# A change to a kernel

A Trainium2 kernel in Tile for eight cores. Each change is traced through the code before it is run; then its result is given, and at the end why.

## The inputs

From the reference program:

~~~python
kernel_name = 'mk_seq_postln_d1_jaxref_r4_3b8f8a'
~~~

The reference program's inputs, by name, type and shape, before any split over the cores:

~~~text
L0_attn_hidden_states: bfloat16 [8, 512, 512]
L0_attn_in_proj_w: bfloat16 [2048, 512]
L0_attn_conv_w: bfloat16 [1024, 4]
L0_attn_conv_b: bfloat16 [1024]
L0_attn_x_proj_w: bfloat16 [64, 1024]
L0_attn_dt_proj_w: bfloat16 [1024, 32]
L0_attn_dt_proj_b: bfloat16 [1024]
L0_attn_A_log: bfloat16 [1024, 16]
L0_attn_D: bfloat16 [1024]
L0_attn_out_proj_w: bfloat16 [512, 1024]
L0_ffn_gate_w: bfloat16 [8, 512]
L0_ffn_expert_w: bfloat16 [8, 512, 512]
L0_ffn_expert_b: bfloat16 [8, 512]
~~~

## The kernel

This version passes the check below.

~~~python
from concourse import mybir
import concourse.bass as bass
F32 = mybir.dt.float32
BF = mybir.dt.bfloat16
FH = mybir.dt.float16
AF = mybir.ActivationFunctionType
ALU = mybir.AluOpType
AX = ("core_a", "core_b", "hbm")
T = 128
NCH = 4
M = 8
NS = 16
NG = NCH * M * 4
def input_shard_spec():
    return {
        "L0_attn_hidden_states": (AX, None, None),
        "L0_ffn_expert_w": (AX, None, None),
        "L0_attn_out_proj_w": (None, AX),
    }
def kernel(tc, ins, outs):
    nc = tc.nc
    PS = bass.MemoryType.PSUM
    g = {k.split("_", 2)[2] if k.startswith("L0_attn") or k.startswith("L0_ffn") else k: v for k, v in ins.items()}
    hid, w_in, conv_w, conv_b = g["hidden_states"], g["in_proj_w"], g["conv_w"], g["conv_b"]
    w_x, w_dt, b_dt, A_log, D_, w_o = g["x_proj_w"], g["dt_proj_w"], g["dt_proj_b"], g["A_log"], g["D"], g["out_proj_w"]
    gate_w, ew, eb = g["gate_w"], g["expert_w"], g["expert_b"]
    out = outs[0]
    groups = [list(range(8))]
    from contextlib import ExitStack
    with ExitStack() as st:
        pool = lambda name, bufs, **k: st.enter_context(tc.tile_pool(name=name, bufs=bufs, **k))
        cst = pool("cst", 1)
        stg = pool("stg", 2)
        wk = pool("wk", 2)
        wk1 = pool("wk1", 1)
        wk3 = pool("wk3", 3)
        dr = pool("dr", 2, space=bass.MemoryType.DRAM)
        pA = pool("pA", 2, space=PS)
        pB = pool("pB", 2, space=PS)
        pY = pool("pY", 1, space=PS)
        pM = pool("pM", 3, space=PS)
        st.enter_context(tc.manual_schedule(engines=None))
        x_sb = cst.tile([128, NCH, 512], BF, name="x_sb")
        ident = cst.tile([128, 128], BF, name="ident")
        identh = cst.tile([128, 128], FH, name="identh")
        ones = cst.tile([128, T], BF, name="ones")
        cw16 = cst.tile([128, M, 5], BF, name="cw16")
        cw = cst.tile([128, M, 5], F32, name="cw")
        smallw = wk.tile([128, 2048], BF, name="h")
        xpn = smallw[:, 0:1024]
        dtn = smallw[:, 1024:2048].rearrange("p (m k) -> p m k", m=M)
        al = cst.tile([128, M, NS], BF, name="al")
        A32 = cst.tile([128, M, NS], F32, name="A32")
        D16 = cst.tile([128, M], BF, name="D16")
        gwn = wk.tile([128, 512], BF, name="te")
        ebp = cst.tile([128, 512], BF, name="ebp")
        bias1 = cst.tile([128, 1], F32, name="bias1")
        g16 = cst.tile([128, 128], BF, name="g16")
        wT = cst.tile([128, 4, 2048], BF, name="wT")
        wall = cst.tile([128, 8, 5, 512], BF, name="wall")
        Dw = cst.tile([128, M, 5, 128], BF, name="Dw")
        DA = cst.tile([128, M, NS, 128], BF, name="DA")
        DD = cst.tile([128, M, 128], BF, name="DD")
        xpT = cst.tile([128, M, 128], BF, name="xpT")
        dtT = cst.tile([128, 1024], BF, name="dtT")
        gwT = cst.tile([128, 4, 128], BF, name="gwT")
        hl = cst.tile([128, M, NS], BF, name="hl")
        NDA = 6
        dAb = [cst.tile([128, 4, T], F32, name=f"dA{i}") for i in range(NDA)]
        py4 = pY.tile([128, 4, T], F32, name="py4")
        wxs = stg.tile([128, 8, 512], BF, name="stg")
        wzs = stg.tile([128, 8, 512], BF, name="stg")
        nc.sync.dma_start(out=x_sb[:, 0, :], in_=hid[0, 0:128, :])
        for i in range(2):
            nc.sync.dma_start(out=wxs[:, 4 * i:4 * i + 4, :], in_=w_in[512 * i:512 * i + 512, :].rearrange("(m p) k -> p m k", p=128))
        nc.scalar.dma_start(out=cw16[:, :, 0:4], in_=conv_w[:, :].rearrange("(m p) k -> p m k", p=128))
        nc.scalar.dma_start(out=cw16[:, :, 4:5], in_=conv_b[:].rearrange("(m p o) -> p m o", p=128, o=1))
        nc.scalar.dma_start(out=al[:], in_=A_log[:, :].rearrange("(m p) n -> p m n", p=128))
        nc.gpsimd.memset(ident[:], 1.0)
        nc.gpsimd.affine_select(out=ident[:], in_=ident[:], pattern=[[-1, 128]], compare_op=ALU.is_equal, fill=0.0, base=0, channel_multiplier=1)
        nc.gpsimd.memset(smallw[:], 0.0)
        nc.gpsimd.memset(bias1[:], 1.0)
        nc.gpsimd.affine_select(out=bias1[:], in_=bias1[:], pattern=[[0, 1]], compare_op=ALU.is_equal, fill=0.0, base=-32, channel_multiplier=1)
        nc.gpsimd.memset(gwn[:], 0.0)
        nc.gpsimd.memset(ones[:], 1.0)
        nc.gpsimd.tensor_copy(identh[:], ident[:])
        for i in range(NDA):
            nc.gpsimd.memset(dAb[i][:, :, 0:1], 0.0)
        nc.scalar.dma_start(out=xpn[0:32, :], in_=w_x[0:32, :])
        nc.scalar.dma_start(out=xpn[64:80, :], in_=w_x[48:64, :])
        nc.scalar.dma_start(out=xpn[96:112, :], in_=w_x[32:48, :])
        nc.scalar.dma_start(out=dtn[:, :, 0:32], in_=w_dt[:, :].rearrange("(m p) k -> p m k", p=128))
        nc.scalar.dma_start(out=dtn[:, :, 32:33], in_=b_dt[:].rearrange("(m p o) -> p m o", p=128, o=1))
        nc.sync.dma_start(out=D16[:], in_=D_[:].rearrange("(m p) -> p m", p=128))
        for i in range(2):
            nc.sync.dma_start(out=wzs[:, 4 * i:4 * i + 4, :], in_=w_in[1024 + 512 * i:1536 + 512 * i, :].rearrange("(m p) k -> p m k", p=128))
        nc.sync.dma_start(out=x_sb[:, 1:4, :], in_=hid[0, 128:512, :].rearrange("(c p) k -> p c k", p=128))
        nc.sync.dma_start(out=gwn[0:8, :], in_=gate_w[:, :])
        alt = [0]
        def pmt(dt=F32, shape=(4, 128)):
            if wide[0]:
                alt[0] = (alt[0] + 1) % 7
                p, nm = [(pM, "pm"), (pA, "pa"), (pM, "pm"), (pB, "pb"), (pM, "pm"), (pA, "pa"), (pB, "pb")][alt[0]]
                return p.tile([128, *shape], dt, name=nm)
            return pM.tile([128, *shape], dt, name="pm")
        wide = [True]
        def acopy(d, s):
            nc.scalar.copy(d, s)
        def vcopy(d, s):
            nc.vector.tensor_copy(d, s)
        def transpose4(dst, srcs, ev, dt=BF):
            p = pmt(dt)
            for j, s in enumerate(srcs):
                nc.tensor.transpose(p[:, j, :], s, (ident if dt == BF else identh)[:])
            ev(dst, p[:])
        def load_exp_ln():
            nc.scalar.add_instruction(mybir.InstLoadActFuncSet(name=nc.get_next_instruction_name(), act_func_set_id=6, engine=mybir.EngineType.Activation))
        def prep_w(half, m, ev):
            src = wzs if half else wxs
            mm = half * 8 + m
            transpose4(wT[:, :, mm * 128:(mm + 1) * 128], [src[:, m, kt * 128:(kt + 1) * 128] for kt in range(4)], ev)
        def prep_Dw(hf):
            for m in range(hf * 4, hf * 4 + 4):
                for k in range(5):
                    nc.vector.tensor_scalar(out=Dw[:, m, k, :], in0=ident[:], scalar1=cw[:, m, k:k + 1], scalar2=None, op0=ALU.mult)
        def prep_xpT(hf, ev):
            transpose4(xpT[:, hf * 4:hf * 4 + 4, :], [xpn[:, (hf * 4 + j) * 128:(hf * 4 + j + 1) * 128] for j in range(4)], ev)
        def prep_dtT(hf, ev):
            transpose4(dtT[:, hf * 512:(hf + 1) * 512].rearrange("p (j d) -> p j d", j=4), [dtn[:, hf * 4 + j, :] for j in range(4)], ev)
        def prep_DA_v(m):
            for n in range(NS):
                nc.vector.tensor_scalar(out=DA[:, m, n, :], in0=ident[:], scalar1=A32[:, m, n:n + 1], scalar2=None, op0=ALU.mult)
        def prep_DA_p(m):
            nc.gpsimd.tensor_tensor(out=DA[:, m], in0=ident[:].unsqueeze(1).to_broadcast([128, NS, 128]),
                                    in1=A32[:, m].unsqueeze(2).to_broadcast([128, NS, 128]), op=ALU.mult)
        def prep_DD():
            nc.gpsimd.tensor_tensor(out=DD[:], in0=ident[:].unsqueeze(1).to_broadcast([128, M, 128]),
                                    in1=D16[:].unsqueeze(2).to_broadcast([128, M, 128]), op=ALU.mult)
        own = {}
        def own_load():
            own["n"] = stg.tile([128, 8, 512], BF, name="stg")
            nc.sync.dma_start(out=own["n"][:, 0:4, :], in_=ew[0].rearrange("(a p) k -> p a k", p=128))
            nc.sync.dma_start(out=own["n"][:, 4, :].rearrange("p (a k) -> p a k", a=4), in_=w_o[:, :].rearrange("(a p) k -> p a k", p=128))
            nc.sync.dma_start(out=ebp[0:8, :], in_=eb[:, :])
            own["t"] = stg.tile([128, 8, 512], BF, name="stg")
        def own_T(i):
            n, t = own["n"], own["t"]
            if i < 4:
                srcs = [n[:, a, i * 128:(i + 1) * 128] for a in range(4)]
            else:
                srcs = [n[:, 4, a * 128:(a + 1) * 128] for a in range(4)]
            transpose4(t[:, i, :].rearrange("p (a o) -> p a o", a=4), srcs, acopy)
        def own_send():
            with tc.collective(replica_groups=groups, shared_outs=[wall[:]], sems=1) as cc:
                (recv,) = cc.sems
                inc = cc.remote_dma_broadcast_einops(wall[:], own["t"][:, 0:5, :], remote_sem=recv, repeat="R p a f -> S p R a f")
                cc.wait_inc(recv, inc, acquire=[wall[:]])
        def prep_gate():
            transpose4(gwT[:], [gwn[:, kt * 128:(kt + 1) * 128] for kt in range(4)], acopy)
        S = [dict() for _ in range(NCH)]
        def pro_xT(c):
            s = S[c]
            s["xT"] = wk1.tile([128, 4, T], BF, name="xT")
            transpose4(s["xT"][:], [x_sb[:, c, kt * 128:(kt + 1) * 128] for kt in range(4)], acopy)
            s["xin"] = wk.tile([128, M, 3 + T], FH, name="xin")
            if c == 0:
                nc.gpsimd.memset(s["xin"][:, :, 0:3], 0.0)
            else:
                nc.gpsimd.tensor_copy(s["xin"][:, :, 0:3], S[c - 1]["xin"][:, :, T:T + 3])
        def mm_w(c, p, j, m):
            for kt in range(4):
                nc.tensor.matmul(p[:, j, :], wT[:, kt, m * 128:(m + 1) * 128], S[c]["xT"][:, kt, :], start=(kt == 0), stop=(kt == 3))
        def pro_in(c, i, ev=acopy):
            s = S[c]
            if i % 2 == 0:
                s["pin"] = pmt()
            p = s["pin"]
            for j in (2 * (i % 2), 2 * (i % 2) + 1):
                mm_w(c, p, j, (i // 2) * 4 + j)
            if i % 2:
                hf = i // 2
                ev(s["xin"][:, hf * 4:hf * 4 + 4, 3:3 + T], p[:])
        def pro_conv(c, i):
            s = S[c]
            if i % 2 == 0:
                s["pc", i // 2] = pmt()
            p = s["pc", i // 2]
            for j in (2 * (i % 2), 2 * (i % 2) + 1):
                m = (i // 2) * 4 + j
                for k in range(4):
                    nc.tensor.matmul(p[:, j, :], Dw[:, m, k, :], s["xin"][:, m, k:k + T], start=(k == 0), stop=False)
                nc.tensor.matmul(p[:, j, :], Dw[:, m, 4, :], ones[:], start=False, stop=True)
        def pro_z(c, i):
            s = S[c]
            if i % 2 == 0:
                s["pz", i // 2] = pmt()
            for j in (2 * (i % 2), 2 * (i % 2) + 1):
                mm_w(c, s["pz", i // 2], j, 8 + (i // 2) * 4 + j)
            if i == 0:
                s["sz"] = wk.tile([128, M, T], FH, name="sz")
            if i % 2:
                hf = i // 2
                acopy(s["sz"][:, hf * 4:hf * 4 + 4, :], s["pz", hf][:])
        def silu_x(c, hf):
            s = S[c]
            if hf == 0:
                s["xc"] = wk.tile([128, M, T], FH, name="xc")
            nc.scalar.activation(s["xc"][:, hf * 4:hf * 4 + 4, :], s["pc", hf][:], AF.Silu)
        def silu_z(c):
            sz = S[c]["sz"]
            nc.scalar.activation(sz[:], sz[:], AF.Silu)
        def pro_silu(c):
            silu_x(c, 0)
            silu_x(c, 1)
            silu_z(c)
            load_exp_ln()
        def pro_xp(c):
            s = S[c]
            xc = s["xc"]
            p = pmt(F32, (512,))
            for m in range(M):
                nc.tensor.matmul(p[:, 0:T], xpT[:, m, :], xc[:, m, :], start=(m == 0), stop=(m == M - 1))
            for m in range(M):
                nc.tensor.matmul(p[:, T:T + NS], xc[:, m, :], xpT[:, m, 96:112], start=(m == 0), stop=(m == M - 1))
            s["dtC"] = wk.tile([128, T], BF, name="dtC")
            nc.scalar.activation(s["dtC"][:], p[:, 0:T], AF.Identity, bias=bias1[:])
            s["BT"] = wk.tile([128, NS], F32, name="BT")
            nc.scalar.copy(s["BT"][:], p[:, T:T + NS])
            cd = dr.tile([NS, T], BF, name="cd")
            nc.sync.dma_start(out=cd[:], in_=s["dtC"][64:80, :])
            s["Cb"] = wk.tile([128, NS, T], BF, name="Cb")
            nc.sync.dma_start(out=s["Cb"][:], in_=cd[:].partition_broadcast(128))
        def pro_Bd(c, q):
            s = S[c]
            if q == 0:
                s["Bd"] = wk.tile([128, NS, T], BF, name="Bd")
            if c == 0:
                for n in range(4 * q, 4 * q + 4):
                    nc.vector.tensor_scalar(out=s["Bd"][:, n, :], in0=ident[:], scalar1=s["BT"][:, n:n + 1], scalar2=None, op0=ALU.mult)
            else:
                nc.gpsimd.tensor_tensor(out=s["Bd"][:, 4 * q:4 * q + 4, :], in0=ident[:].unsqueeze(1).to_broadcast([128, 4, 128]),
                                        in1=s["BT"][:, 4 * q:4 * q + 4].unsqueeze(2).to_broadcast([128, 4, 128]), op=ALU.mult)
        def pro_dt(c, hf):
            s = S[c]
            if hf == 0:
                s["dl"] = wk.tile([128, M, T], BF, name="dl")
            p = pmt()
            for j in range(4):
                m = hf * 4 + j
                nc.tensor.matmul(p[:, j, :], dtT[:, m * 128:(m + 1) * 128], s["dtC"][:], start=True, stop=True)
            a = wk.tile([128, 4, T], F32, name="spa")
            nc.scalar.activation(a[:], p[:], AF.Abs)
            nc.scalar.activation(a[:], a[:], AF.Exp, scale=-1.0)
            nc.scalar.activation(a[:], a[:], AF.Ln, bias=1.0)
            s["spp", hf] = (p, a)
        def pro_sp(c, hf):
            s = S[c]
            p, a = s["spp", hf]
            sl = slice(hf * 4, hf * 4 + 4)
            nc.vector.scalar_tensor_tensor(out=s["dl"][:, sl, :], in0=p[:], scalar=0.0, in1=a[:], op0=ALU.max, op1=ALU.add)
            u = wk.tile([128, 4, T], BF, name="u")
            nc.vector.tensor_tensor(out=u[:], in0=s["dl"][:, sl, :], in1=s["xc"][:, sl, :], op=ALU.mult)
            s["u", hf] = u
        def pro_u(c, hf):
            s = S[c]
            if hf == 0:
                s["uT"] = wk.tile([128, 1024], BF, name="uT")
            transpose4(s["uT"][:, hf * 512:(hf + 1) * 512].rearrange("p (j d) -> p j d", j=4), [s["u", hf][:, j, :] for j in range(4)], acopy)
        def pro_da0(c):
            s = S[c]
            e = wk1.tile([128, M, NS], F32, name="e0")
            nc.gpsimd.tensor_tensor(out=e[:], in0=A32[:], in1=s["dl"][:, :, 0:1].to_broadcast([128, M, NS]), op=ALU.mult)
            s["da0"] = wk1.tile([128, M, NS], F32, name="da0")
            nc.scalar.activation(s["da0"][:], e[:], AF.Exp)
        gt = {}
        def g_pa(G):
            c, m, q = G // 32, (G // 4) % 8, G % 4
            s = S[c]
            pa = pA.tile([128, 4, T], F32, name="pa")
            for j in range(4):
                nc.tensor.matmul(pa[:, j, :], DA[:, m, 4 * q + j, :], s["dl"][:, m, :], start=True, stop=True)
            s["pa", m, q] = pa
        def g_exp(G):
            c, m, q = G // 32, (G // 4) % 8, G % 4
            dA = dAb[G % NDA]
            nc.scalar.activation(dA[:, :, 1:], S[c]["pa", m, q][:, :, 1:], AF.Exp)
        def g_pb(G):
            c, m, q = G // 32, (G // 4) % 8, G % 4
            s = S[c]
            pb = pB.tile([128, 4, T], F32, name="pb")
            nc.tensor.matmul(pb[:].rearrange("p a t -> p (a t)"), s["uT"][:, m * 128:(m + 1) * 128],
                             s["Bd"][:, 4 * q:4 * q + 4, :].rearrange("p a t -> p (a t)"), start=True, stop=(c == 0))
            if c > 0:
                nc.tensor.matmul(pb[:, :, 0], ident[:], gt[c, m][:, 4 * q:4 * q + 4], start=False, stop=True)
            s["pb", m, q] = pb
        def g_gt(c, m):
            if 0 < c < NCH:
                gt[c, m] = wk.tile([128, NS], BF, name="gt")
                nc.gpsimd.tensor_tensor(out=gt[c, m][:], in0=S[c]["da0"][:, m, :], in1=hl[:, m, :], op=ALU.mult)
        def g_scan(G):
            c, m, q = G // 32, (G // 4) % 8, G % 4
            s = S[c]
            if q == 0:
                s["h", m] = wk.tile([128, NS, T], BF, name="h")
            nc.vector.tensor_tensor_scan(s["h", m][:, 4 * q:4 * q + 4, :].rearrange("p a t -> p (a t)"),
                                         dAb[G % NDA][:].rearrange("p a t -> p (a t)"), s["pb", m, q][:].rearrange("p a t -> p (a t)"),
                                         0.0, ALU.mult, ALU.add)
        def g_prod(G):
            c, m, q = G // 32, (G // 4) % 8, G % 4
            s = S[c]
            h = s["h", m]
            pr = wk3.tile([128, 8, T], BF, name="pr")
            k = 4 * (q - 1)
            nc.gpsimd.tensor_tensor(out=pr[:], in0=h[:, k:k + 8, :], in1=s["Cb"][:, k:k + 8, :], op=ALU.mult)
            s["pr", m, q] = pr
            if q == 3 and c + 1 < NCH:
                nc.gpsimd.tensor_copy(hl[:, m, :], h[:, :, T - 1])
        def g_py(G, half):
            c, m, q = G // 32, (G // 4) % 8, G % 4
            s = S[c]
            py = py4[:, m % 4, :]
            if q == 1 and half == 0:
                nc.tensor.matmul(py, DD[:, m, :], s["xc"][:, m, :], start=True, stop=False)
            for j in range(4 * half, 4 * half + 4):
                nc.tensor.matmul(py, ident[:], s["pr", m, q][:, j, :], start=False, stop=(q == 3 and j == 7))
        def g_gate(c, m):
            s = S[c]
            if m == 0:
                s["yg"] = wk1.tile([128, M, T], BF, name="yg")
            nc.vector.tensor_tensor(out=s["yg"][:, m, :], in0=py4[:, m % 4, :], in1=s["sz"][:, m, :], op=ALU.mult)
        def ln_stats(src, eps=1e-5):
            st6 = wk.tile([128, 6], F32, name="st6")
            mv = wk.tile([128, 2], F32, name="mv")
            rs = wk.tile([128, 2], F32, name="rs")
            ve = wk.tile([128, 2], F32, name="ve")
            nc.vector.bn_stats(st6[:], src)
            nc.vector.bn_aggr(mv[:], st6[:])
            nc.vector.tensor_scalar(out=ve[:, 0:1], in0=mv[:, 1:2], scalar1=eps, scalar2=None, op0=ALU.add)
            nc.vector.tensor_scalar(out=ve[:, 1:2], in0=mv[:, 0:1], scalar1=-1.0, scalar2=None, op0=ALU.mult)
            nc.scalar.activation(rs[:, 0:1], ve[:, 0:1], AF.Ln)
            nc.scalar.activation(rs[:, 0:1], rs[:, 0:1], AF.Exp, scale=-0.5)
            nc.scalar.activation(rs[:, 1:2], ve[:, 1:2], AF.Copy, scale=rs[:, 0:1])
            return rs
        def ln_apply(dst, src, rs):
            nc.scalar.activation(dst, src, AF.Identity, bias=rs[:, 1:2], scale=rs[:, 0:1])
        def epi_out(c, i):
            s = S[c]
            if i == 0:
                s["po"] = pmt(F32, (512,))
                nc.tensor.matmul(s["po"][:], ident[:], x_sb[:, c, :], start=True, stop=False)
            for m in ((0, 1), (2, 3, 4), (5, 6, 7))[i]:
                nc.tensor.matmul(s["po"][:], s["yg"][:, m, :], wall[:, m, 4, :], start=False, stop=(m == M - 1))
        def epi_ln1(c):
            s = S[c]
            s["rs1"] = ln_stats(s["po"][:])
            s["x1"] = wk1.tile([128, 512], FH, name="x1")
            ln_apply(s["x1"][:], s["po"][:], s["rs1"])
        def epi_x1T(c):
            s = S[c]
            s["x1T"] = wk1.tile([128, 4, T], FH, name="x1T")
            transpose4(s["x1T"][:], [s["x1"][:, kt * 128:(kt + 1) * 128] for kt in range(4)], acopy, FH)
        def epi_gate1(c):
            s = S[c]
            p = pmt(F32, (512,))
            for kt in range(4):
                nc.tensor.matmul(p[:, 0:8], s["x1T"][:, kt, :], gwT[:, kt, 0:8], start=(kt == 0), stop=(kt == 3))
            lg = wk1.tile([128, 8], F32, name="lg")
            nc.vector.tensor_copy(lg[:], p[:, 0:8])
            t8 = wk1.tile([128, 8], F32, name="t8")
            nc.vector.max(t8[:], lg[:])
            nm = wk1.tile([128, 1], F32, name="nm")
            nc.vector.tensor_scalar(out=nm[:], in0=t8[:, 0:1], scalar1=-1.0, scalar2=None, op0=ALU.mult)
            e8 = wk1.tile([128, 8], F32, name="e8")
            nc.scalar.activation(e8[:], lg[:], AF.Exp, bias=nm[:])
            s["gate"] = (lg, t8, e8)
        def epi_gate2(c):
            s = S[c]
            lg, t8, e8 = s["gate"]
            ge = wk.tile([128, 8], F32, name="ge")
            sm = wk.tile([128, 1], F32, name="sm")
            nc.vector.scalar_tensor_tensor(out=ge[:], in0=lg[:], scalar=t8[:, 1:2], in1=e8[:], op0=ALU.is_ge, op1=ALU.mult, accum_out=sm[:])
            nc.vector.reciprocal(sm[:], sm[:])
            nc.vector.tensor_scalar(out=ge[:], in0=ge[:], scalar1=sm[:], scalar2=None, op0=ALU.mult)
            s["ge"] = ge
            nc.vector.tensor_copy(g16[:, 0:8], ge[:])
        def epi_gate3(c):
            s = S[c]
            pt = pmt(BF)
            nc.tensor.transpose(pt[:, 0, :], g16[:], ident[:])
            s["gT"] = wk1.tile([128, 128], BF, name="gT")
            nc.scalar.copy(s["gT"][:], pt[:, 0, :])
        def epi_moe_mm(c, e):
            s = S[c]
            p = pmt(F32, (512,))
            for kt in range(4):
                nc.tensor.matmul(p[:], s["x1T"][:, kt, :], wall[:, e, kt, :], start=(kt == 0), stop=(kt == 3))
            s["pe", e] = p
        def epi_moe_ev(c, e):
            s = S[c]
            te = wk.tile([128, 512], BF, name="te")
            nc.scalar.activation(te[:], s["pe", e][:], AF.Copy, scale=s["ge"][:, e:e + 1])
            s["te", e] = te
        def epi_moe_pf(c):
            s = S[c]
            s["pf"] = pmt(F32, (512,))
            nc.tensor.matmul(s["pf"][:], identh[:], s["x1"][:], start=True, stop=False)
            nc.tensor.matmul(s["pf"][:], s["gT"][:], ebp[:], start=False, stop=False)
        def epi_moe_acc(c, e):
            s = S[c]
            nc.tensor.matmul(s["pf"][:], ident[:], s["te", e][:], start=False, stop=(e == 7))
        def epi_fin(c):
            s = S[c]
            rs = ln_stats(s["pf"][:])
            s["res"] = wk1.tile([128, 512], BF, name="res")
            ln_apply(s["res"][:], s["pf"][:], rs)
        def epi_send(c):
            s = S[c]
            ev = stg.tile([128, 8, 512], BF, name="stg")
            with tc.collective(replica_groups=groups, shared_outs=[ev[:]], sems=1) as cc:
                (recv,) = cc.sems
                inc = cc.remote_dma_broadcast_einops(ev[:], s["res"][:], remote_sem=recv, repeat="R p f -> S p R f")
                cc.wait_inc(recv, inc, acquire=[ev[:]])
            s["ev"] = ev
        def epi_store(c):
            nc.sync.dma_start(out=out[:, c * 128:(c + 1) * 128, :].rearrange("r p f -> p r f"), in_=S[c]["ev"][:])
        def U(cost, gap, f, *a):
            return (cost, gap, lambda: f(*a))
        def pro_phase1(c):
            L = [U(264, 0, pro_xT, c)]
            L += [U(528, 1 if i == 0 else 0, pro_in, c, i) for i in range(4)]
            L += [U(528, 0, pro_z, c, i) for i in range(4)]
            L += [U(660, 0, pro_conv, c, i) for i in range(4)]
            return L
        def pro_phase2(c):
            A = [U(1100, 1, pro_xp, c), U(264, 1, pro_dt, c, 0), U(0, 1, pro_sp, c, 0), U(264, 0, pro_dt, c, 1), U(0, 1, pro_sp, c, 1), U(0, 0, pro_da0, c)]
            B = [U(0, 0, pro_Bd, c, 0), U(264, 1, pro_u, c, 0), U(0, 0, pro_Bd, c, 1), U(264, 0, pro_u, c, 1), U(0, 0, pro_Bd, c, 2), U(0, 0, pro_Bd, c, 3)]
            return A, B
        def weave(A, B):
            out_ = []
            na, nb = len(A), len(B)
            ib = 0
            for ia, a in enumerate(A):
                out_.append(a)
                while ib * na < (ia + 1) * nb and ib < nb:
                    out_.append(B[ib])
                    ib += 1
            return out_ + B[ib:]
        def moe_units(c):
            L = []
            for e in range(8):
                L.append(U(1060, 0, epi_moe_mm, c, e))
                L.append(U(0, 0, epi_moe_ev, c, e))
                if e == 0:
                    L.append(U(530, 0, epi_moe_pf, c))
                else:
                    L.append(U(264, 0, epi_moe_acc, c, e - 1))
            L.append(U(264, 1, epi_moe_acc, c, 7))
            L.append(U(0, 0, epi_fin, c))
            return L
        def bg_list(c):
            if c == 0:
                L = []
                for m in range(8):
                    L.append(U(264, 0, prep_w, 1, m, acopy))
                L += [U(528, 1 if i == 0 else 0, pro_z, 0, i) for i in range(4)]
                L.append(U(0, "hole3", lambda: [silu_z(0), load_exp_ln()]))
                L.append(U(0, 0, own_load))
                L += pro_phase1(1)
                L.append(U(0, "hole4", pro_silu, 1))
                A, B = pro_phase2(1)
                L += A + weave(B, [U(264, 0, own_T, i) for i in range(5)] + [U(264, 0, prep_gate)])
                L.append(U(0, 0, own_send))
                return L
            e = c - 1
            E1 = [U(800, 0, epi_out, e, 0), U(800, 0, epi_out, e, 1), U(800, 0, epi_out, e, 2), U(0, 1, epi_ln1, e)]
            E2 = [U(264, 2, epi_x1T, e), U(100, 1, epi_gate1, e), U(0, 2, epi_gate2, e), U(60, 1, epi_gate3, e)]
            if c + 1 < NCH:
                P1 = pro_phase1(c + 1)
                L = P1[0:5] + [U(0, "s8", lambda: None)] + E1[0:3] + P1[5:9] + E1[3:] + P1[9:11] + E2[0:1] + P1[11:]
                A, B = pro_phase2(c + 1)
                L += [U(0, "hole4", pro_silu, c + 1)] + weave(A, E2[1:])
                L += weave(moe_units(e), B)
            else:
                L = [U(0, "s8", lambda: None)] + E1 + E2 + moe_units(e)
            L += [U(0, 2, epi_send, e), U(0, 5, epi_store, e)]
            return L
        nc.vector.tensor_copy(cw[:], cw16[:])
        prep_Dw(0)
        pro_xT(0)
        load_exp_ln()
        nc.scalar.activation(A32[:], al[:], AF.Exp)
        nc.gpsimd.tensor_scalar(out=A32[:], in0=A32[:], scalar1=-1.0, scalar2=None, op0=ALU.mult)
        for m in range(3, 6):
            prep_DA_p(m)
        prep_DD()
        for m in range(8):
            prep_w(0, m, acopy if m % 2 else vcopy)
            if m in (3, 5):
                pro_in(0, (m - 3) // 2, acopy)
            if m == 7:
                pro_in(0, 2, acopy)
                pro_in(0, 3, acopy)
        prep_Dw(1)
        prep_xpT(0, vcopy)
        prep_xpT(1, vcopy)
        for i in range(4):
            pro_conv(0, i)
        silu_x(0, 0)
        silu_x(0, 1)
        load_exp_ln()
        prep_dtT(0, vcopy)
        prep_dtT(1, vcopy)
        prep_DA_v(0)
        pro_xp(0)
        pro_dt(0, 0)
        pro_dt(0, 1)
        for q in range(4):
            pro_Bd(0, q)
        pro_sp(0, 0)
        pro_sp(0, 1)
        pro_u(0, 0)
        pro_u(0, 1)
        prep_DA_v(1)
        prep_DA_v(2)
        nc.gpsimd.memset(g16[:], 0.0)
        nc.gpsimd.memset(ebp[:], 0.0)
        for m in range(6, 8):
            prep_DA_p(m)
        wide[0] = False
        LE = NDA - 2
        npa = 0
        exp_done = {-1: 0.0, -2: 0.0}
        act_free = 0.0
        for n in range(2):
            g_pa(n)
            g_exp(n)
            exp_done[n] = 0.0
            npa += 1
        g_pb(0)
        bg = []
        PYL = 4
        GTL = 3
        for G in range(NG + PYL + GTL + 1):
            k = G % 32
            if k == 0 and G < NG:
                assert not bg, len(bg)
                bg = bg_list(G // 32)
                total = sum(u[0] for u in bg)
                nun = len(bg)
                spent, since, done = 0.0, 9, 0
            if G + 1 < NG:
                g_pb(G + 1)
            emitted = 0
            while npa < NG and npa <= G + LE and emitted < 2 and (exp_done[npa - 2] <= G + 0.5 or npa <= G + 1):
                g_pa(npa)
                g_exp(npa)
                act_free = max(act_free, G) + 0.45
                exp_done[npa] = act_free
                npa += 1
                emitted += 1
            if G < NG:
                g_scan(G)
                if G % 2 == 1:
                    g_prod(G)
                if G % 4 == 1 and G + 4 < NG:
                    g_gt((G + 4) // 32, ((G + 4) // 4) % 8)
            for half in range(2):
                P = G - PYL - half
                if P >= 0 and P % 2 == 1 and P < NG:
                    g_py(P, half)
            P = G - PYL - GTL
            if P >= 0 and P % 4 == 0:
                g_gate((P - 1) // 32, ((P - 1) // 4) % 8) if P > 0 else None
            since += 1
            here = 0.0
            last = (k == 31 or G >= NG - 1)
            while bg:
                cost, gap, f = bg[0]
                hole = 0
                if gap == "s8":
                    if k < 8:
                        break
                elif isinstance(gap, str):
                    hole = int(gap[4:])
                elif since < gap and not last:
                    break
                if not last and cost and (spent + cost / 2 > total * (k + 1) / 30.0 or (here and here + cost > 1400)):
                    break
                here += cost
                bg.pop(0)
                f()
                act_free = max(act_free, G) + hole
                spent += cost
                done += 1
                since = 0
        wide[0] = True
        c = NCH - 1
        for i in range(3):
            epi_out(c, i)
        epi_ln1(c)
        epi_x1T(c)
        epi_gate1(c)
        epi_gate2(c)
        for e in range(8):
            epi_moe_mm(c, e)
            if e == 1:
                epi_gate3(c)
                epi_moe_pf(c)
            epi_moe_ev(c, e)
            if e > 1:
                epi_moe_acc(c, e - 1)
            elif e == 1:
                epi_moe_acc(c, 0)
        epi_moe_acc(c, 7)
        epi_fin(c)
        epi_send(c)
        epi_store(c)
~~~

## The check

Each version is built for the chip and then run in the instruction-level simulator with its race detector on. The run must end, and the outputs must be finite and agree with the reference within bounds. A version can fail by a data race, a semaphore race, a deadlock, NaN or inf, wrong values, a read of memory that it has not written, or a refusal by the build. The simulator fills memory that was never written with NaN and refuses most reads of bytes that still belong to an earlier tile. Tile gives a tile its slot at its first write; tiles of one tag take their slots in the order in which the code first writes them, while other ready work may be reordered; a deadlock over slots is found when the kernel is built. The race detector takes semaphore waits and drains, with what follows from them, as order. Queue order serves between TensorE's matmuls and transposes, except in the row-tile case below; on another engine it does not order a compute instruction's write after an earlier compute instruction's read, whatever the distance. It also counts as data races, when nothing orders them, two engines on one PSUM bank and 32-partition quadrant, reads included; two matmuls from different row tiles of one tiling mode into one bank and quadrant; and two Pool instructions in which different Q7 cores both read or both write the same 16 partitions, the cores being counted from each operand's start partition. A wait on an engine's compute instruction covers its earlier compute instructions. Most reads of SBUF or PSUM bytes last written under another tensor's name are refused, padding included.

## Change 1, to the kernel above

~~~diff
--- before.py
+++ after.py
@@ -52,7 +52,7 @@
         al = cst.tile([128, M, NS], BF, name="al")
         A32 = cst.tile([128, M, NS], F32, name="A32")
         D16 = cst.tile([128, M], BF, name="D16")
-        gwn = wk.tile([128, 512], BF, name="te")
+        gwn = wk3.tile([128, 512], BF, name="te")
         ebp = cst.tile([128, 512], BF, name="ebp")
         bias1 = cst.tile([128, 1], F32, name="bias1")
         g16 = cst.tile([128, 128], BF, name="g16")
@@ -248,7 +248,7 @@
             for j in range(4):
                 m = hf * 4 + j
                 nc.tensor.matmul(p[:, j, :], dtT[:, m * 128:(m + 1) * 128], s["dtC"][:], start=True, stop=True)
-            a = wk.tile([128, 4, T], F32, name="spa")
+            a = wk1.tile([128, 4, T], F32, name="spa")
             nc.scalar.activation(a[:], p[:], AF.Abs)
             nc.scalar.activation(a[:], a[:], AF.Exp, scale=-1.0)
             nc.scalar.activation(a[:], a[:], AF.Ln, bias=1.0)
@@ -397,7 +397,7 @@
             s["pe", e] = p
         def epi_moe_ev(c, e):
             s = S[c]
-            te = wk.tile([128, 512], BF, name="te")
+            te = wk3.tile([128, 512], BF, name="te")
             nc.scalar.activation(te[:], s["pe", e][:], AF.Copy, scale=s["ge"][:, e:e + 1])
             s["te", e] = te
         def epi_moe_pf(c):
@@ -424,7 +424,11 @@
         def epi_store(c):
             nc.sync.dma_start(out=out[:, c * 128:(c + 1) * 128, :].rearrange("r p f -> p r f"), in_=S[c]["ev"][:])
         def U(cost, gap, f, *a):
-            return (cost, gap, lambda: f(*a))
+            def run():
+                f(*a)
+            run.conv = f is pro_conv
+            return (cost, gap, run)
+        EPACE = [0.0, 10400.0, 10400.0]
         def pro_phase1(c):
             L = [U(264, 0, pro_xT, c)]
             L += [U(528, 1 if i == 0 else 0, pro_in, c, i) for i in range(4)]
@@ -445,44 +449,34 @@
                     out_.append(B[ib])
                     ib += 1
             return out_ + B[ib:]
-        def moe_units(c):
-            L = []
+        def epi_units(c):
+            L = [U(800, 0, epi_out, c, 0), U(800, 0, epi_out, c, 1), U(800, 0, epi_out, c, 2), U(0, 1, epi_ln1, c),
+                 U(264, 3, epi_x1T, c), U(100, 1, epi_gate1, c), U(0, 1, epi_gate2, c), U(60, 1, epi_gate3, c)]
             for e in range(8):
                 L.append(U(1060, 0, epi_moe_mm, c, e))
                 L.append(U(0, 0, epi_moe_ev, c, e))
-                if e == 0:
+                if e == 1:
                     L.append(U(530, 0, epi_moe_pf, c))
-                else:
-                    L.append(U(264, 0, epi_moe_acc, c, e - 1))
-            L.append(U(264, 1, epi_moe_acc, c, 7))
-            L.append(U(0, 0, epi_fin, c))
+                elif e > 1:
+                    L.append(U(264, 0, epi_moe_acc, c, e - 2))
+            L += [U(264, 1, epi_moe_acc, c, 6), U(264, 0, epi_moe_acc, c, 7), U(0, 0, epi_fin, c), U(0, 2, epi_send, c), U(0, 5, epi_store, c)]
             return L
-        def bg_list(c):
+        def pro_list(c):
+            L = []
             if c == 0:
-                L = []
                 for m in range(8):
                     L.append(U(264, 0, prep_w, 1, m, acopy))
                 L += [U(528, 1 if i == 0 else 0, pro_z, 0, i) for i in range(4)]
                 L.append(U(0, "hole3", lambda: [silu_z(0), load_exp_ln()]))
                 L.append(U(0, 0, own_load))
-                L += pro_phase1(1)
-                L.append(U(0, "hole4", pro_silu, 1))
-                A, B = pro_phase2(1)
-                L += A + weave(B, [U(264, 0, own_T, i) for i in range(5)] + [U(264, 0, prep_gate)])
-                L.append(U(0, 0, own_send))
+            if c + 1 == NCH:
                 return L
-            e = c - 1
-            E1 = [U(800, 0, epi_out, e, 0), U(800, 0, epi_out, e, 1), U(800, 0, epi_out, e, 2), U(0, 1, epi_ln1, e)]
-            E2 = [U(264, 2, epi_x1T, e), U(100, 1, epi_gate1, e), U(0, 2, epi_gate2, e), U(60, 1, epi_gate3, e)]
-            if c + 1 < NCH:
-                P1 = pro_phase1(c + 1)
-                L = P1[0:5] + [U(0, "s8", lambda: None)] + E1[0:3] + P1[5:9] + E1[3:] + P1[9:11] + E2[0:1] + P1[11:]
-                A, B = pro_phase2(c + 1)
-                L += [U(0, "hole4", pro_silu, c + 1)] + weave(A, E2[1:])
-                L += weave(moe_units(e), B)
-            else:
-                L = [U(0, "s8", lambda: None)] + E1 + E2 + moe_units(e)
-            L += [U(0, 2, epi_send, e), U(0, 5, epi_store, e)]
+            P1 = pro_phase1(c + 1)
+            A, B = pro_phase2(c + 1)
+            if c > 0:
+                P1 = P1[:5] + [U(0, "s8", lambda: None)] + P1[5:]
+            L += P1 + [U(0, "hole4", pro_silu, c + 1)]
+            L += A + (B if c > 0 else weave(B, [U(264, 0, own_T, i) for i in range(5)] + [U(264, 0, prep_gate)] + [U(0, 0, own_send)]))
             return L
         nc.vector.tensor_copy(cw[:], cw16[:])
         prep_Dw(0)
@@ -512,11 +506,11 @@
         prep_dtT(1, vcopy)
         prep_DA_v(0)
         pro_xp(0)
-        pro_dt(0, 0)
-        pro_dt(0, 1)
         for q in range(4):
             pro_Bd(0, q)
+        pro_dt(0, 0)
         pro_sp(0, 0)
+        pro_dt(0, 1)
         pro_sp(0, 1)
         pro_u(0, 0)
         pro_u(0, 1)
@@ -537,17 +531,48 @@
             exp_done[n] = 0.0
             npa += 1
         g_pb(0)
-        bg = []
         PYL = 4
-        GTL = 3
-        for G in range(NG + PYL + GTL + 1):
+        pq, eq = [], []
+        locked = False
+        state = {"p": [0.0, 0.0, 9], "e": [0.0, 0.0, 9]}
+        def pop(q, key, limit, here, k, force):
+            nonlocal locked, act_free
+            stt = state[key]
+            used = 0.0
+            while q:
+                cost, gap, f = q[0]
+                hole = 0
+                if gap == "s8":
+                    if k < 8:
+                        break
+                elif isinstance(gap, str):
+                    hole = int(gap[4:])
+                elif stt[2] < gap and not force:
+                    break
+                if cost and not force and (stt[0] + cost / 2 > limit or (here + used and here + used + cost > 1500)):
+                    break
+                q.pop(0)
+                f()
+                act_free = max(act_free, G) + hole
+                stt[0] += cost
+                used += cost
+                stt[2] = 0
+                if key == "p":
+                    locked = (locked or f.conv) and not hole
+            return used
+        for G in range(NG + PYL + 3):
             k = G % 32
+            c = G // 32
             if k == 0 and G < NG:
-                assert not bg, len(bg)
-                bg = bg_list(G // 32)
-                total = sum(u[0] for u in bg)
-                nun = len(bg)
-                spent, since, done = 0.0, 9, 0
+                assert not pq, len(pq)
+                pq = pro_list(c)
+                state["p"] = [0.0, sum(u[0] for u in pq), 9]
+            if k == 8 and 0 < c < NCH:
+                eq += epi_units(c - 1)
+                state["e"][1] += sum(u[0] for u in epi_units(c - 1))
+            P = G - PYL - 2
+            if P >= 0 and P % 4 == 3:
+                g_gate(P // 32, (P // 4) % 8)
             if G + 1 < NG:
                 g_pb(G + 1)
             emitted = 0
@@ -568,31 +593,20 @@
                 P = G - PYL - half
                 if P >= 0 and P % 2 == 1 and P < NG:
                     g_py(P, half)
-            P = G - PYL - GTL
-            if P >= 0 and P % 4 == 0:
-                g_gate((P - 1) // 32, ((P - 1) // 4) % 8) if P > 0 else None
-            since += 1
-            here = 0.0
-            last = (k == 31 or G >= NG - 1)
-            while bg:
-                cost, gap, f = bg[0]
-                hole = 0
-                if gap == "s8":
-                    if k < 8:
-                        break
-                elif isinstance(gap, str):
-                    hole = int(gap[4:])
-                elif since < gap and not last:
-                    break
-                if not last and cost and (spent + cost / 2 > total * (k + 1) / 30.0 or (here and here + cost > 1400)):
-                    break
-                here += cost
-                bg.pop(0)
-                f()
-                act_free = max(act_free, G) + hole
-                spent += cost
-                done += 1
-                since = 0
+            if G >= NG:
+                continue
+            for key in state:
+                state[key][2] += 1
+            PEND = 27.0
+            here = pop(pq, "p", state["p"][1] * (k + 1) / PEND, 0.0, k, k >= 28)
+            if eq and not locked:
+                if c < NCH - 1:
+                    lim = EPACE[c] * (k - 7) / 24.0 + sum(EPACE[1:c])
+                else:
+                    lim = sum(EPACE) + (state["e"][1] - sum(EPACE)) * (k + 1) / 30.0
+                pop(eq, "e", lim, here, k, False)
+        while eq:
+            eq.pop(0)[2]()
         wide[0] = True
         c = NCH - 1
         for i in range(3):
~~~

### Trace

1. Hunks in order.
 - `gwn` and `te` move from `wk` (2 slots) to `wk3` (3 slots).
 - `spa` moves from `wk` to `wk1`, so from 2 slots to 1.
 - `U` returns `run` with a `conv` mark, and `EPACE` is added.
 - `moe_units` and the epilogue part of `bg_list` become `epi_units`; `te` is accumulated two experts late.
 - `pro_list` holds only the prologue units.
 - The startup order of `pro_dt`, `pro_Bd` and `pro_sp` changes.
 - The main loop gets two queues, `pq` and `eq`. `g_gate` moves to the loop head, at `P = G - PYL - 2`, `P % 4 == 3`.
 - Leftover `eq` units are drained after the loop.
 - Tags touched: `te`, `spa`, `pm` (3 banks), and by timing, among others, `yg`, `x1`, `ge` and `stg`.

2. `te`: `gwn` shares tag `te` in `wk3`, and its last reader is `prep_gate`, in chunk 0's prologue. The first `te` tile is written in chunk 1. With the two-late accumulation, te(e-2), te(e-1) and te(e) are live when acc(e-2) is issued, which is three tiles in three slots. te(e+1) follows acc(e-2), which frees one. At the start, te0 and te1 are live, then `pf`, then te2, then acc(0). That closes. Growth is 1 KiB per partition for `te`, while `spa` gives back 2 KiB, so space shrinks.

3. `spa` with one slot: `a` is written in `pro_dt` and last read in `pro_sp`. The new startup order is dt0, sp0, dt1, sp1. `pro_phase2` lists dt0, sp0, dt1, sp1 as well. The second `a` is therefore always first written after the first one's last reader has been issued, and the ScalarE wait is met by an earlier VectorE instruction. Closed by `pro_sp(0, 0)` standing before `pro_dt(0, 1)`.

4. `pm`, three slots with `wide[0] = False`: could a fourth tile be live?
 - The prologue holds one tile (`pin`, `pz`, or the `pro_dt` tile until `pro_sp`), except for `pc0` and `pc1` during conv.
 - The epilogue holds `po` or `pf`, plus `pe`. `epi_moe_ev` has cost 0 and gap 0, so it pops in the same call as its `epi_moe_mm`, and `pe` does not outlive the call.
 - During conv, `locked` stops the epilogue with at most `po` or `pf` live. The count is then 1 + 2 = 3.
 - `pro_silu` has a hole of 4, so `locked` becomes False after it. No fourth tile appears.

5. `yg` is `wk1.tile([128, M, T], BF, name="yg")`: one slot, taken by the first write in `g_gate(c, 0)`. Its readers are the matmuls in `epi_out(c, 0..2)`, which read m = 0,1, then 2,3,4, then 5,6,7. Are all three `epi_out(0, ·)` issued before `g_gate(1, 0)` claims the slot?

6. When does `g_gate(1, 0)` come? `P = G - 6` and `P % 4 == 3`. P = 35 gives `P // 32` = 1 and `(35 // 4) % 8` = 0, so G = 41, k = 9, at the head of the iteration. The last gate of chunk 0 is P = 31, at G = 37. In the earlier code, `P = G - 7` with `P % 4 == 0` put `g_gate(1, 0)` at P = 36, G = 43.

7. When do the `epi_out(0, ·)` units come? `eq` is filled at k = 8, which is G = 40, and popped only at the end of an iteration. The limit is `EPACE[1] * (k - 7) / 24`, with `sum(EPACE[1:1])` = 0.
 - G = 40: limit 433. First unit: 0 + 400 = 400, not above 433. The prologue total is 7128 + 1628 + 528 = 9284, its limit 9284·9/27 = 3094, with 2376 spent; one `pro_z` pops (528), the next would need 3168. `here` = 528 and 528 + 800 = 1328, not above 1500. `epi_out(0, 0)` pops. The second needs 800 + 400 = 1200 > 433 and stops.
 - G = 41: limit 867. 1200 > 867, so nothing pops.
 - G = 42: limit 1300, so `epi_out(0, 1)` can pop.
 - The third needs 1600 + 400 = 2000; k = 11 gives 1733 and k = 12 gives 2167, so G = 44 at the earliest.
 The force flag is False for `eq`. `g_gate(1, 0)` is thus issued before `epi_out(0, 1)` and `epi_out(0, 2)`.

8. For comparison, the earlier loop allowed 1400 per iteration and 23230·9/30 = 6969 at k = 8. That puts `epi_out` at G = 40, 41 and 42, ahead of the gate at G = 43, so the one slot sufficed there. The change moves the gate two groups forward and the readers back.

9. Does the late reader depend on the gate? The VectorE write of the new `yg` waits until the old tile's readers on TensorE finish, which includes `epi_out(0, 2)`. TensorE work issued after the gate and before that reader:
 - `g_py(37, 0)` at G = 41 writes `py4[:, 1, :]`. `py4` is one bank, [128, 4, 128] fp32 = 2 KiB, and the gate reads `py4[:, 0, :]` from it on VectorE. The Trainium skill's PSUM page says two engines in one bank and quadrant collide whatever the address, so the write has to be ordered after that earlier read.
 - `g_pb(43)` at G = 42 needs one of two `pb` slots, held by pb(41) and pb(42). Slot 41 is freed by `g_scan(41)`, which stands behind the gate on VectorE.
 Both TensorE instructions precede `epi_out(0, 1)`. The gate waits for `epi_out(0, 2)`; `epi_out(0, 2)` stands behind `g_py(37, 0)`; that waits for the gate. This is a cycle.

10. Could reordering open the cycle? The kernel enters `tc.manual_schedule(engines=None)`, whose effect is not spelled out in the printed lines; the name and the hand-paced loop point to program order. A free scheduler could pull `epi_out(0, 1)` and `epi_out(0, 2)` ahead of `g_py(37, 0)`, since their other inputs (chunk 0's gates at G ≤ 37, and `wall`) are ready. That is the one way out.

11. Remaining places: after its last group the loop still runs to G = 133, because `range(NG + PYL + 3)` = range(135). The last gate needs P = 127, so G = 133, which is reached. `g_gate(3, 0)` falls at G = 105 with EPACE lagging; epilogue 0 alone costs 13946 against 10400 for chunk 1, so `epi_out(1, ·)` is later than `g_gate(2, 0)` at G = 73 by a wide margin. The same cycle would recur there.

12. Forecast: slots and order of `te`, `spa` and `pm` hold. The single `yg` slot is claimed for chunk 1 before two of chunk 0's three readers are issued, and the TensorE queue in front of them waits on that claim. The build should find a deadlock; only free reordering would avert it.

Verdict before the run: it deadlocks (chance of passing: 8 in 100).

### Result

The version deadlocked.

~~~text
concourse.bass_interp.DeadlockException: Deadlock detected!
Tile yg_1557 (needed by I-1558, InstTensorTensor from kernel.py::330) is waiting for a slot of tag 'yg' (without tag= or offset=, a tile's tag is its name) of pool 'wk1' (bufs=1); all of that tag's slots are held by yg_777.
If the tiles on a line above must be live at the same time, raise bufs= for their tag or give some of them another tag.
Core 0, ins I-1568, InstTensorScalarPtr from kernel.py::305 deadlocked waiting for instruction I-1558, InstTensorTensor from kernel.py::330 to start in instruction I-1568
Core 0, ins I-1570, InstTensorTensor from kernel.py::314 deadlocked waiting for instruction I-1568, InstTensorScalarPtr from kernel.py::305 to complete in instruction I-1570
Core 0, ins I-1572, InstTensorTensor from kernel.py::299 deadlocked waiting for instruction I-1570, InstTensorTensor from kernel.py::314 to start in instruction I-1572
Core 0, ins I-1573, InstMatmult from kernel.py::323 deadlocked waiting for instruction I-1558, InstTensorTensor from kernel.py::330 to complete in instruction I-1573
Core 0, ins I-1574, InstMatmult from kernel.py::325 deadlocked waiting for instruction I-1558, InstTensorTensor from kernel.py::330 to complete in instruction I-1574
Core 0, ins I-1574, InstMatmult from kernel.py::325 deadlocked waiting for instruction I-1573, InstMatmult from kernel.py::323 to start in instruction I-1574
Core 0, ins I-1575, InstMatmult from kernel.py::325 deadlocked waiting for instruction I-1558, InstTensorTensor from kernel.py::330 to complete in instruction I-1575
Core 0, ins I-1575, InstMatmult from kernel.py::325 deadlocked waiting for instruction I-1574, InstMatmult from kernel.py::325 to start in instruction I-1575
Core 0, ins I-1576, InstMatmult from kernel.py::325 deadl
~~~

## Trying a fix

Steps 5 to 9 found this fault. `yg_777` is chunk 0's tile and `yg_1557` chunk 1's; I-1558 is the multiply in `g_gate(1, 0)`, and I-1573 and I-1574 are `g_py` matmuls waiting for it. A second `yg` slot breaks the cycle and keeps both queues.

~~~diff
--- before.py
+++ after.py
@@ -327,5 +327,5 @@
             s = S[c]
             if m == 0:
-                s["yg"] = wk1.tile([128, M, T], BF, name="yg")
+                s["yg"] = wk.tile([128, M, T], BF, name="yg")
             nc.vector.tensor_tensor(out=s["yg"][:, m, :], in0=py4[:, m % 4, :], in1=s["sz"][:, m, :], op=ALU.mult)
         def ln_stats(src, eps=1e-5):
@@ -412,5 +412,5 @@
             s = S[c]
             rs = ln_stats(s["pf"][:])
-            s["res"] = wk1.tile([128, 512], BF, name="res")
+            s["res"] = wk3.tile([128, 512], BF, name="te")
             ln_apply(s["res"][:], s["pf"][:], rs)
         def epi_send(c):
~~~

`yg` of chunks 2 and 3 is claimed at G = 73 and 105, after `epi_out(0, 2)` and `epi_out(1, 2)`, so two slots suffice. They cost 2 KiB, of which the change freed 1; `res` in tag `te` frees the other, leaving the passing kernel's total. `epi_fin` follows the last accumulation, so a `te` slot is free, and `epi_send` precedes the next epilogue. The remaining risk is a later hidden deadlock over `pm` or `da0`; a recount finds none. Chance of passing: 85 in 100.

The patched version passed the check.

The run confirms that two `yg` slots close the deadlock and that the build accepts `res` in tag `te`; no run tested either line alone, and the patched version was not run on a chip. The patch cures the fault and keeps both queues. It gives up the separate `res` slot: a later `te` write may have to wait until the send has read `res`.

## Why change 1 failed

A slot is given at the first write and comes free only after the old tile's last use, here its last reader. That is Tile's rule; the message states only that the one slot is held. A one-slot tile is therefore safe in a hand-ordered queue only if all its old readers are issued before the next first write, or if neither those readers nor anything ahead of them in their queue waits, directly or through another engine, for that write. Before the change the pacing alone kept this order for `yg`, with the readers of the old tile ending one group before the gate.

On a chip. The build stops while the instructions are being ordered, so no program exists and nothing reaches a chip.

The trace in hindsight. The forecast was right. Steps 6 and 7 decided it, with step 9 closing the cycle. One figure is false: step 11 lets the loop run to G = 133, but `range(135)` ends at G = 134; the last gate, at G = 133, is reached all the same. Step 10 rested on a guess about `tc.manual_schedule(engines=None)`; the result settles that the `epi_out` matmuls were not pulled ahead of `g_py`. The `py4` link of step 9 is confirmed; of its second link the printed part of the message shows only the scan, I-1568, waiting for the gate, and neither `g_pb(43)` nor an `epi_out` matmul appears there. Step 11's recurrence at later chunks was not reached by the failing run. In the patched version it is absent: `epi_out(1, 2)` needs 15946, which its limit passes at k = 20 of chunk 2; `locked` and the gaps of `epi_send` and `epi_store` ahead of it in `eq` hold it to about G = 93, still before `g_gate(3, 0)` at G = 105.

To carry over. When a change re-paces hand-ordered queues, recount for each first write whether all readers of the tile whose slot it reuses are issued before it. Where some are not, check whether one of them, or anything ahead of it on its engine, waits on that write, directly or through another engine.
